# A change to a kernel

A Trainium2 kernel in raw Bass. Each change is traced through the code before it is run; then its result is given, and at the end why.

## The inputs

From the reference program:

~~~python
kernel_name = 'mk_xattn_ffn_d1_seqx_r8_4cdfe2'
~~~

The reference program's inputs, by name, type and shape:

~~~text
x: float32 [8, 128, 128]
ctx_1024: float32 [8, 128, 128]
L0_xattn_igate_w: float32 [8, 384]
L0_xattn_igate_b: float32 [8]
L0_xattn_fgate_w: float32 [8, 384]
L0_xattn_fgate_b: float32 [8]
L0_xattn_ln_scale: float32 [128]
L0_ffn_expert_tokens: float32 [8, 128]
L0_ffn_W1: float32 [8, 128, 512]
L0_ffn_b1: float32 [8, 512]
L0_ffn_W2: float32 [8, 512, 512]
L0_ffn_b2: float32 [8, 512]
L0_ffn_W3: float32 [8, 512, 128]
L0_ffn_b3: float32 [8, 128]
~~~

## The kernel

This version passes the check below. Parts that the changes do not touch are left out, as marked.

~~~python
from collections import namedtuple
from contextlib import ExitStack
import numpy as np
import concourse.bass as bass
from concourse import mybir
F32 = mybir.dt.float32
F32R = mybir.dt.float32r
BF16 = mybir.dt.bfloat16
F16 = mybir.dt.float16
I32 = mybir.dt.int32
U32 = mybir.dt.uint32
ALU = mybir.AluOpType
ACT = mybir.ActivationFunctionType
AX = mybir.AxisListType
B, S, D = 8, 128, 128
NH = 8
DH = D // NH
BH = B * NH
NE = 8
HID = 512
MC = HID // 128
T = B * S
# ... lines 23 to 25 left out
MAIN = 320
CHUNKS = 9
GAP = 3 * 128 - MAIN
# ... lines 29 to 35 stand in the diff
STEPS = (CHUNKS - 3) // RC
LAYER = {1: slice(0, HID), 2: slice(HID, HID + MC * HID), 3: slice(HID + MC * HID, HID + MC * HID + MC * D)}
WCOLS = HID + MC * HID + MC * D
def build(nc, x, ctx, igw, igb, fgw, fgb, lns, et, W1, b1, W2, b2, W3, b3, out):
    es = ExitStack()
    with es:
        def sb(name, shape, dt=F32):
            return es.enter_context(nc.sbuf_tensor(name, shape, dt))
        def sem(name):
            return es.enter_context(nc.semaphore(name))
        xnd = nc.dram_tensor("xn_rows", (T + PAD, D), F32, kind="Internal").ap()
        wraw = sb("wraw", [128, NE, WCOLS])
        whi = [sb("whi0", [128, WCOLS], F32R)]
        wlo = [sb("wlo0", [128, WCOLS], F32R)]
        identf = sb("identf", [128, 128])
        identb = sb("identb", [128, 128], BF16)
# ... lines 52 to 58 stand in the diff
        tokval = sb("tokval", [128, B])
        padval = sb("padval", [128, NC // 3, 3])
        ebase = sb("ebase", [128, NE])
        zrow = sb("zrow", [128, D])
        ones64 = sb("ones64", [BH, S])
# ... lines 64 to 70 stand in the diff
        b3h = sb("b3h", [128, NE])
        ohk = sb("ohk", [128, B, 2, NE])
        maskb = sb("maskb", [128, B, NE], BF16)
# ... lines 74 to 80 stand in the diff
        sl = sb("sl", [128, B, 2])
        slf = sb("slf", [128, B, 2])
        cf = sb("cf", [128, B, 2])
        rf = sb("rf", [128, B, 2])
        padterm = sb("padterm", [128, NC])
        ids = sb("ids", [128, NC], U32)
        cntf = sb("cntf", [128, 1])
        cnti = sb("cnti", [128, 1], I32)
# ... lines 89 to 93 left out
        def at(name, shape, dt=F32):
            return attn.enter_context(nc.sbuf_tensor(name, shape, dt))
# ... lines 96 to 108 left out
        um = at("um", [128, S])
# ... lines 110 to 113 left out
        qbd = at("qbd", [128, 2, NH, S])
        dec = at("dec", [128, 2, NH, S])
# ... lines 116 to 118 left out
        den = at("den", [128, 2, 2, NH])
        rden = at("rden", [128, 2, 2, NH])
        gates = ExitStack()
        def gt(name, shape, dt=F32):
            return gates.enter_context(nc.sbuf_tensor(name, shape, dt))
# ... lines 124 to 126 left out
        logf = gt("logf", [BH, S])
        lsum = gt("lsum", [BH, S])
        cm = gt("cm", [BH, S])
# ... lines 130 to 132 left out
        hn = at("hn", [128, 2, 2, D])
        hl = at("hl", [128, 2, 2, D])
        st2 = at("st2", [128, 2, 2, 6])
# ... lines 136 to 152 stand in the diff
        whi.append(sb("whi1", [128, WCOLS], F32R))
        wlo.append(sb("wlo1", [128, WCOLS], F32R))
        xg = sb("xg", [128, 2, 3, D])
        xhi = sb("xhi", [128, MAIN], F32R)
        xlo = sb("xlo", [128, MAIN], F32R)
# ... lines 158 to 164 left out
        ys = sb("ys", [128, 2, 3, D])
        bank = [es.enter_context(nc.psum_tensor(f"bank{i}", [128, 512], F32)) for i in range(8)]
        names = """
# ... lines 168 to 179 stand in the diff
        r_l2 r_gelu2 r_g2h r_g2l r_l3 r_yT r_y r_ys r_added
        """.split()
# ... lines 182 to 184 left out
        gathered = [s.gathered0, s.gathered1]
# ... lines 186 to 190 left out
        def most_tokens(engine):
            engine.wait_ge(s.cnti_done, 1)
            return engine.value_load(cnti[0:1, 0:1], min_val=0, max_val=T)
        def qk_bank(b, half):
            return bank[(2 * b + half) % 3]
# ... lines 196 to 208 stand in the diff
            half = B // 2
            for i in range(2):
                sp.dma_start(xs[:, i * half:(i + 1) * half, :],
                             x[i * half:(i + 1) * half].rearrange("b s d -> s b d")).then_inc(x_in[i], 16)
                sp.dma_start(cs_in[:, i * half:(i + 1) * half, :],
# ... lines 214 to 221 stand in the diff
                    for q in range(3):
                        sp.wait_ge(s.part_done, q + 1)
                        sp.dma_start(RH[3 * NH + q:3 * NH + q + 1, :, :], parts[BH:128, q, :]).then_inc(s.max_in, 16)
                    sp.wait_ge(s.lt_ones, 1)
                    sp.dma_start(LT[0:3 * NH, 0, :], parts[0:NH, :, :]).then_inc(s.lt0_in, 16)
# ... lines 227 to 245 left out
        def _(pool):
# ... lines 247 to 296 left out
            g.memset(trib[:], 1.0).then_inc(s.const_zero, 1)
            g.memset(zrow[:], 0.0).then_inc(s.const_zero, 1)
            g.memset(prefb[:, 0, :], 0.0).then_inc(s.const_zero, 1)
# ... lines 300 to 306 stand in the diff
            g.iota(tokval[:], pattern=[[S, B]], base=-2 * T, channel_multiplier=1,
                   allow_small_or_imprecise_dtypes=True).then_inc(s.iota_done, 1)
            g.iota(padval[:], pattern=[[0, NC // 3], [128, 3]], base=-T, channel_multiplier=1,
# ... lines 310 to 316 left out
            def weights_lo(e, layer):
                hi, lo = ((s.whi1_done, s.wlo1_done), None, (s.whi3_done, s.wlo3_done))[layer - 1]
# ... lines 319 to 335 stand in the diff
                    make_qbd(2 * j + 2)
                if j >= 1:
                    rsqrt(rs2, ve2, s.ve2_done, s.rs2_done, j - 1)
                if j + 1 < NP:
# ... lines 340 to 354 stand in the diff
                    col = CHUNKS * e + c
                    g.indirect_dma_start(out=xg[0:n, e % 2, c, :], out_offset=None, in_=xnd,
                                         in_offset=bass.IndirectOffsetOnAxis(ap=ids[0:n, col:col + 1], axis=0))\
                        .then_inc(gathered[e % 2], 16)
            def scatter(e):
# ... lines 360 to 362 left out
                for c in range(3):
# ... lines 364 to 367 left out
                    g.indirect_dma_start(out=out, out_offset=bass.IndirectOffsetOnAxis(ap=ids[0:n, col:col + 1], axis=0),
                                         in_=ys[0:n, e % 2, c, :], in_offset=None, compute_op=ALU.add)\
                        .then_inc(s.added, 16)
# ... lines 371 to 382 stand in the diff
                if e >= 1:
# ... lines 384 to 415 left out
        def _(act):
# ... lines 417 to 445 left out
            def weights_hi(e, layer, pieces=range(MC)):
# ... lines 447 to 452 left out
                for a_ in [c.start + HID * k for k in (pieces if layer == 2 else (0,))]:
                    a.activation(whi[e % 2][:, a_:a_ + HID], wraw[:, e, a_:a_ + HID], ACT.Copy).then_inc(done, 1)
            def decay(b):
                if b >= 2:
                    act.wait_ge(s.pv_ps, b - 1)
                for half in range(2):
                    act.wait_ge(s.arg_ps, 2 * b + half + 1)
# ... lines 460 to 472 stand in the diff
                    weights_hi(0, 1)
                elif j < NP:
# ... lines 475 to 481 left out
                elif j < NP:
# ... lines 483 to 489 stand in the diff
                for m in ms:
                    act.wait_ge(psd, MC * e + m + 1)
                    if e >= 1:
                        act.wait_ge(split, MC * (e - 1) + m + 1)
                    a.activation(dst[:, m, :], bank[m][:, 0:MAIN], ACT.Gelu,
                                 bias=smt[:, col + MC * e + m:col + MC * e + m + 1]).then_inc(done, 1)
            def scale_y(e):
# ... lines 497 to 501 left out
                if e == NE - 1:
                    for c in range(3):
                        cols = slice(128 * c, min(128 * c + 128, MAIN))
                        a.activation(yT[:, cols], bank[4][:, cols], ACT.Identity, bias=b3h[:, e:e + 1], scale=0.5)\
                            .then_inc(s.yT_done, 1)
# ... lines 507 to 516 stand in the diff
                if e >= 1:
# ... lines 518 to 541 left out
        def _(dve):
# ... lines 543 to 560 left out
            def gate_part(c):
                return gwt[:].rearrange("p (g h c) -> p g h c", g=2, c=3)[:, :, :, c]\
                    .unsqueeze(1).to_broadcast([128, B, 2, NH])
            for gg in range(2):
# ... lines 565 to 582 stand in the diff
            dve.wait_ge(s.softplus_done, 1)
            v.scalar_tensor_tensor(out=logf[:], in0=fgt[:], scalar=0.0, in1=nabs[:], op0=ALU.min, op1=ALU.subtract)\
# ... lines 585 to 597 stand in the diff
            v.tensor_copy(parts[:, 0, :], um[:]).then_inc(s.part_done, 1)
            dve.wait_ge(s.part_done, 1)
            v.tensor_tensor(um1[:], um[:], parts[:, 0, :], ALU.subtract).then_inc(s.um1_done, 1)
# ... lines 601 to 615 left out
            def normalise_and_route(j, r):
# ... lines 617 to 619 left out
                if norm:
                    pv = pv_bank[p][:, 0:2 * NH * (DH + 1)].rearrange("p (i h c) -> p i h c", i=2, c=DH + 1)
# ... lines 622 to 679 stand in the diff
                    for i in range(2):
                        v.scalar_tensor_tensor(out=hl[:, p, i, :], in0=hn[:, p, i, :], scalar=mv2[:, 2 * j + i, 0:1],
                                               in1=lnsb[:], op0=ALU.subtract, op1=ALU.mult).then_inc(s.hl_done, 1)
                if route:
                    dve.wait_ge(s.cf_done, r + 1)
                    v.scalar_tensor_tensor(out=rf[:, pair, :], in0=cf[:, pair, :], scalar=-128.0, in1=sl[:, pair, :],
# ... lines 686 to 696 stand in the diff
                p = j % 2
# ... lines 698 to 704 left out
                if choose:
                    pair = slice(2 * c, 2 * c + 2)
# ... lines 707 to 713 left out
                if choose:
                    for i in range(2):
                        dve.wait_ge(s.top_done, 2 * c + i + 1)
                        v.max_index(topi[:, 2 * c + i, :], top[:, 2 * c + i, :], score_bank(c)[:, 256 + 8 * i:264 + 8 * i])\
                            .then_inc(s.topi_done, 1)
                if res:
# ... lines 720 to 736 stand in the diff
                        .then_inc(s.mask_done, 1)
                    dve.wait_ge(s.mask_done, c + 1)
                    for b in (2 * c, 2 * c + 1):
                        if b >= 1:
                            dve.wait_ge(s.pref_done, b)
                        v.tensor_tensor(prefb[:, b + 1, :], prefb[:, b, :], maskb[:, b, :], ALU.add).then_inc(s.pref_done, 1)
            def norm2(j):
                dve.wait_ge(s.rs3_done, j + 1)
                for b in (2 * j, 2 * j + 1):
                    v.tensor_scalar(xn[:, b, :], x2[:, b, :], mv3[:, b, 0:1], rs3[:, b:b + 1], ALU.subtract, ALU.mult)\
                        .then_inc(s.xn_done, 1)
# ... lines 748 to 787 stand in the diff
                def low(m):
                    dve.wait_ge(hd, MC * e + m + 1)
                    v.tensor_tensor(gl[:, m, :], g[:, m, :], gh[:, m, :].bitcast(F32), ALU.subtract).then_inc(ld, 1)
                for m in ms:
                    dve.wait_ge(gd, MC * e + m + 1)
                    v.tensor_copy(gh[:, m, :], g[:, m, :]).then_inc(hd, 1)
# ... lines 794 to 805 stand in the diff
                if e == NE - 1:
                    for c in range(3):
                        dve.wait_ge(s.y_ps, e + 1 + c)
                        v.tensor_copy(ys[:, e % 2, c, :], y_bank(e, c)[:, 128 * c:128 * c + D]).then_inc(s.ys_done, 1)
# ... lines 810 to 823 stand in the diff
                if e >= 1:
# ... lines 825 to 864 left out
        def _(pe):
            t = nc.tensor
            def keep_warm(n, scratch=bank[2]):
                for _ in range(n):
                    t.matmul(scratch[:], onesb[:], onesb[:].unsqueeze(1).to_broadcast([128, 4, 128]), start=True, stop=True)
# ... lines 870 to 891 left out
            for b in range(B):
                if b % 4 == 0:
                    pe.wait_ge(s.qT_done, b // 4 + 1)
# ... lines 895 to 901 stand in the diff
                    if 2 * b + half >= 3:
                        pe.wait_ge(s.cw_done, 2 * b + half - 2)
                    t.matmul(qk_bank(b, half)[:], cT[:, b, :],
                             qbd[:, b % 2, half * 4:half * 4 + 4, :].rearrange("p h t -> p (h t)"),
                             start=True, stop=True).then_inc(s.qk_ps, 1)
# ... lines 907 to 923 left out
            def values(b):
# ... lines 925 to 928 left out
                for h in range(NH):
                    pe.wait_ge(s.cw_done, 2 * b + h // 4 + 1)
                    c = (DH + 1) * (NH * (b % 2) + h)
                    last = t.matmul(pv_bank[b // 2 % 2][:, c:c + DH + 1], cw[:, b % 2, h, :], v1[:, b, h, :],
# ... lines 933 to 952 stand in the diff
                if j == 0:
# ... lines 954 to 978 stand in the diff
                if j == 0:
                    keep_warm(WARM["gate scans"])
                    pe.wait_ge(s.em_done, 1)
                    pe.wait_ge(s.smt_done, 1)
                    t.transpose(misc[:, 0:BH], em[:], identf[0:BH, 0:BH]).then_inc(s.emT_ps, 1)
# ... lines 984 to 996 left out
            values(B - 1)
# ... lines 998 to 1014 stand in the diff
                last.then_inc(s.xT_ps, 1)
            def product(dst, e, layer, m, ks, ahi, alo, ready=None):
                p = e % 2
                n = 0
                for k in range(ks):
                    if ready is not None:
                        ready(k)
                    for w, act_ in ((whi, ahi), (wlo, ahi), (whi, alo)):
                        last = t.matmul(dst, wcol(w, p, layer, k, m), act_(k), start=(n == 0), stop=(n == 3 * ks - 1))
                        n += 1
                return last
            def layer1(e):
                pe.wait_ge(s.xlo_done, e + 1)
                pe.wait_ge(s.wlo1_done, e + 1)
                for m in range(MC):
                    if e >= 1:
                        pe.wait_ge(s.gelu2_done, MC * (e - 1) + m + 1)
                    product(bank[m][:, 0:MAIN], e, 1, m, 1, lambda k: xhi[:], lambda k: xlo[:]).then_inc(s.l1_ps, 1)
            def layer2(e):
                def ready(k):
                    pe.wait_ge(s.wlo2_done, MC * e + k + 1)
                    pe.wait_ge(s.g1l_done, MC * e + k + 1)
# ... lines 1037 to 1044 stand in the diff
                def ready(k):
                    pe.wait_ge(s.g2l_done, MC * e + k + 1)
# ... lines 1047 to 1051 left out
            def y_transpose(e):
# ... lines 1053 to 1055 left out
                for c in range(3):
                    if e == NE - 1:
                        pe.wait_ge(s.yT_done, e + 1 + c)
                    n = min(128, MAIN - 128 * c)
# ... lines 1060 to 1068 stand in the diff
                if e + 1 < NE:
                    layer1(e + 1)
# ... lines 1071 to 1074 left out
            with pe.If(most > MAIN):
                with pe.Fori(0, NE) as e:
                    for c in range(STEPS):
                        n = STEPS * e + c + 1
                        pe.wait_ge(s.r_gathered, 16 * RC * n)
                        for j in range(RC):
                            last = t.transpose(bank[5][:, 128 * j:128 * j + 128], xg[:, 0, j, :], identf[:])
# ... lines 1082 to 1085 left out
                        for m in range(MC):
                            last = product(bank[m][:, 0:REST], 0, 1, m, 1, lambda k: xhi[:, 0:REST], lambda k: xlo[:, 0:REST])
# ... lines 1088 to 1118 left out
~~~

## The check

Each version is built for the chip and then run in the instruction-level simulator with its race detector on. The run must end, and the outputs must be finite and agree with the reference within bounds. A version can fail by a data race, a semaphore race, a deadlock, NaN or inf, wrong values, a read of memory that it has not written, or a refusal by the build. The simulator fills memory that was never written with NaN and refuses most reads of bytes that still belong to an earlier tile.

## Change 1, to the kernel above

~~~diff
--- before.py
+++ after.py
@@ -29,7 +29,7 @@
 PLACES = CHUNKS * 128
 RC = 2
 REST = RC * 128
-WARM = {"inputs": 8, "gate weights": 2, "gate scans": 8, "gate rows": 14, "last choice": 6, "token lists": 14, "first split": 5}
+WARM = {"inputs": 8, "gate weights": 2, "gate scans": 8, "gate rows": 14, "last choice": 2}
 PAD = 3 * 128
 ROUND = 1.5 * 2.0 ** 23
 NC = NE * CHUNKS
@@ -52,7 +52,7 @@
         negb = sb("negb", [128, 128], BF16)
         trib = sb("trib", [128, 128], BF16)
         onesb = sb("onesb", [128, 128], BF16)
-        iota = sb("iota", [128, 128])
+        places = sb("places", [128, MAIN])
         iotab = sb("iotab", [128, 128], F16)
         hmask = sb("hmask", [128, NH])
         minus_half = sb("minus_half", [128, NH])
@@ -64,7 +64,10 @@
         onecol = sb("onecol", [128, 1])
         gw = sb("gw", [48, 128])
         gwt = sb("gwt", [128, 48])
-        sm = sb("sm", [80, 128])
+        sm = sb("sm", [72, 128])
+        ets = sb("ets", [NE, D])
+        etsum = sb("etsum", [NE, 1])
+        selv = sb("selv", [128, 2, B])
         smt = sb("smt", [128, 80])
         gbias = sb("gbias", [128, 1])
         lnsb = sb("lnsb", [128, D])
@@ -74,7 +77,6 @@
         prefb = sb("prefb", [128, B + 1, NE], BF16)
         top = sb("top", [128, B, 8])
         topi = sb("topi", [128, B, 8], U32)
-        topf = sb("topf", [128, B, 2])
         beyond = sb("beyond", [128, 2, NE])
         place = sb("place", [128, 2, NE])
         placed = sb("placed", [128, 2, 2, NE])
@@ -136,17 +138,18 @@
         mv2 = at("mv2", [128, B, 2])
         ve2 = at("ve2", [128, B])
         rs2 = at("rs2", [128, B])
+        mark = ExitStack()
+        wq = mark.enter_context(nc.sbuf_tensor("wq", [128, B * (BH * 2 + NH)], F32))
+        wc = mark.enter_context(nc.sbuf_tensor("wc", [128, B * (BH * 2 + NH)], F32))
+        mark.close()
         x2 = at("x2", [128, B, D])
         st3 = at("st3", [128, 2, 2, 6])
         mv3 = at("mv3", [128, B, 2])
         ve3 = at("ve3", [128, B])
         rs3 = at("rs3", [128, B])
         xn = qn
-        xnT = at("xnT", [128, 2, S])
-        mark = ExitStack()
-        wq = mark.enter_context(nc.sbuf_tensor("wq", [128, B * (BH * 2 + NH)], F32))
-        wc = mark.enter_context(nc.sbuf_tensor("wc", [128, B * (BH * 2 + NH)], F32))
-        mark.close()
+        x2T = at("x2T", [128, 2, S])
+        sel = [qbd[:].rearrange("p i h t -> p (i h t)"), dec[:].rearrange("p i h t -> p (i h t)")]
         ohb = at("ohb", [128, 2 * B, 128], F16)
         oha = at("oha", [128, 2 * B, NC], F16)
         attn.close()
@@ -168,12 +171,12 @@
         gw_in gw_T gwt_done x_in0 x_in1 ctx_in0 ctx_in1 small_in bias_in w_in0 w_in1 w_in2 w_in3 w_in4 w_in5 w_in6 w_in7
         ones_done const_zero const_done iota_done ve1_done rs1_done st1_done mv1_done qn_done sm_T smt_done b3h_done
         qT_ps cT_ps qT_done cT_done wq_zero wpad_done v1_done gates_ps
-        fgt_done nabs_done expn_done softplus_done logf_done lsum_done u_done cm_done mld_done um_done em_done
+        fgt_done nabs_done expn_done softplus_done logf_done scan_done mld_done um_done em_done
         um1_done part_done emT_ps max_in lt0_in lt1_in lt_in emT_done emTe_done delta_done rh_done lt_ones
-        qbd_done qk_ps arg_ps dec_done cw_done pv_ps den1_done den2_done den_done rden_done hn_done st2_done mv2_done
+        qbd_done qk_ps arg_ps dec_done cw_done pv_ps den_done hn_done st2_done mv2_done
         ve2_done rs2_done hl_done x2_done st3_done mv3_done ve3_done rs3_done xn_done xnT_ps xnT_done score_ps
-        top_done topi_done topf_done oh_done mask_done pref_done rank_ps beyond_done place_done base_done placed_done
-        sl_done slf_done cf_done rf_done ohb_pool oha_pool onehots_dve lists_ps padterm_done ids_done cnt_done cnti_done
+        top_done topi_done et_sum et_done selv_done sel_abs sel0_act sel1_pool sel_dve sel0_ps sel1_ps oh_done mask_done pref_done rank_ps beyond_done place_done placing_done
+        cf_done rf_done oha_pool onehots_dve lists_ps padterm_done ids_done cnt_done cnti_done
         xn_out x2_out gathered0 gathered1 whi1_done whi2_done whi3_done wlo1_done wlo2_done wlo3_done xT_ps xhi_done xlo_done l1_ps gelu1_done g1h_done
         g1l_done l2_ps gelu2_done g2h_done g2l_done l3_ps yT_done y_ps ys_done added
         r_turn r_whi r_wlo r_ids r_bias r_gathered r_xT r_xhi r_xlo r_l1 r_gelu1 r_g1h r_g1l
@@ -196,13 +199,19 @@
         arg_bank = bank[3:5]
         pv_bank = bank[5:7]
         misc = bank[7]
-        lists_bank = bank[0]
+        lists_bank = bank[7]
         def xnT_bank(j):
             return misc if j < B // 2 - 2 else bank[1]
         def y_bank(e, c):
             return bank[6] if e < NE - 1 else bank[c]
         def score_bank(j):
             return misc if j < B // 2 - 2 else bank[2]
+        def rank_cols(j):
+            return slice(288 + 2 * NE * (j % 2), 288 + 2 * NE * (j % 2 + 1))
+        def chosen(x, b):
+            return sel[x][:, MAIN * (b % 6):MAIN * (b % 6) + MAIN]
+        def x_bank(e):
+            return bank[6] if e == 1 else bank[5]
         block = es.enter_context(nc.Block())
         @block.sync
         def _(sp):
@@ -214,8 +223,9 @@
                              ctx[i * half:(i + 1) * half].rearrange("b s d -> s b d")).then_inc(ctx_in[i], 16)
             for lo, rows, src in ((0, NE * MC, b1.rearrange("e (m p) -> (e m) p", p=128)),
                                   (32, NE * MC, b2.rearrange("e (m p) -> (e m) p", p=128)),
-                                  (64, NE, b3), (72, NE, et)):
+                                  (64, NE, b3)):
                 sp.dma_start(sm[lo:lo + rows, :], src).then_inc(s.small_in, 16)
+            sp.dma_start(ets[:], et).then_inc(s.small_in, 16)
             sp.wait_ge(s.small_in, 16 * 4)
             for e in range(NE):
                 if e == 2:
@@ -300,7 +310,7 @@
             pool.wait_ge(s.const_zero, 11)
             g.affine_select(out=trib[:], in_=trib[:], compare_op=ALU.is_gt, fill=0.0, base=0,
                             pattern=[[1, 128]], channel_multiplier=-1).then_inc(s.const_done, 1)
-            g.iota(iota[:], pattern=[[1, 128]], base=0, channel_multiplier=0,
+            g.iota(places[:], pattern=[[1, MAIN]], base=1, channel_multiplier=0,
                    allow_small_or_imprecise_dtypes=True).then_inc(s.iota_done, 1)
             g.iota(iotab[:], pattern=[[1, 128]], base=0, channel_multiplier=0,
                    allow_small_or_imprecise_dtypes=True).then_inc(s.iota_done, 1)
@@ -319,17 +329,18 @@
                 c = LAYER[layer]
                 pool.wait_ge(hi, e + 1)
                 g.tensor_tensor(wlo[e % 2][:, c], wraw[:, e, c], whi[e % 2][:, c].bitcast(F32), ALU.subtract).then_inc(lo, 1)
-            def rows_onehot(j):
-                pool.wait_ge(s.rf_done, j + 1)
-                for b in (2 * j, 2 * j + 1):
-                    for k in range(2):
-                        g.tensor_scalar(ohb[:, 2 * b + k, :], iotab[:], rf[:, b, k:k + 1], None, ALU.is_equal)\
-                            .then_inc(s.ohb_pool, 1)
-            def chunks_onehot(j):
-                for b in (2 * j, 2 * j + 1):
-                    for k in range(2):
-                        g.tensor_scalar(oha[:, 2 * b + k, :], iotab[:, 0:NC], cf[:, b, k:k + 1], tokval[:, b:b + 1],
-                                        ALU.is_equal, ALU.mult).then_inc(s.oha_pool, 1)
+            def onehots(b):
+                pool.wait_ge(s.rf_done, b // 2 + 1)
+                for n in range(2):
+                    g.tensor_scalar(ohb[:, 2 * b + n, :], iotab[:], rf[:, b, n:n + 1], None, ALU.is_equal)\
+                        .then_inc(s.oha_pool, 1)
+                    g.tensor_scalar(oha[:, 2 * b + n, :], iotab[:, 0:NC], cf[:, b, n:n + 1], tokval[:, b:b + 1],
+                                    ALU.is_equal, ALU.mult).then_inc(s.oha_pool, 1)
+            def choose_rows(b):
+                if b == 0:
+                    pool.wait_ge(s.pv_ps, B)
+                pool.wait_ge(s.selv_done, 2 * (b // 2) + 2)
+                g.tensor_scalar(chosen(1, b), places[:], selv[:, 1, b:b + 1], None, ALU.is_equal).then_inc(s.sel1_pool, 1)
             NP = B // 2
             for j in range(NP + 1):
                 if j + 1 < NP:
@@ -340,15 +351,15 @@
                     make_qbd(2 * j + 3)
                 if j >= 1:
                     rsqrt(rs3, ve3, s.ve3_done, s.rs3_done, j - 1)
-                if j >= NP - 1:
-                    rows_onehot(j - NP + 1)
                 if j == 2:
                     weights_lo(0, 1)
-            chunks_onehot(0)
-            chunks_onehot(1)
+            for b in range(6):
+                choose_rows(b)
+            for b in range(6):
+                onehots(b)
             weights_lo(0, 3)
             def gather(e):
-                if e >= 2:
+                if e >= 4:
                     pool.wait_ge(s.xT_ps, e - 1)
                 for c in range(3):
                     n = min(128, MAIN - 128 * c)
@@ -371,12 +382,11 @@
             pool.wait_ge(s.ids_done, 1)
             pool.wait_ge(s.xn_out, 16 * (B + 1))
             pool.wait_ge(s.x2_out, 16 * (B + 1))
-            gather(0)
-            gather(1)
+            gather(2)
             for e in range(NE):
                 if e + 1 < NE:
                     weights_lo(e + 1, 1)
-                if e + 2 < NE:
+                if 1 <= e and e + 2 < NE:
                     gather(e + 2)
                 if e + 1 < NE:
                     weights_lo(e + 1, 3)
@@ -460,13 +470,22 @@
                     a.activation(dec[:, b % 2, half * 4:half * 4 + 4, :],
                                  arg_bank[half][:].rearrange("p (h t) -> p h t", t=S), ACT.Exp).then_inc(s.dec_done, 1)
             NP = B // 2
-            for j in range(NP + 2):
+            def keep_x2T(j):
+                act.wait_ge(s.xnT_ps, j + 1)
+                a.activation(x2T[:], xnT_bank(j)[:, 0:2 * S].rearrange("p (i t) -> p i t", t=S), ACT.Copy)\
+                    .then_inc(s.xnT_done, 1)
+            def choose_rows(b):
+                if b == 0:
+                    act.wait_ge(s.qk_ps, 2 * B)
+                act.wait_ge(s.selv_done, 2 * (b // 2) + 1)
+                a.activation(chosen(0, b), places[:], ACT.Abs, bias=selv[:, 0, b:b + 1], scale=-1.0).then_inc(s.sel_abs, 1)
+                act.wait_ge(s.sel_abs, b + 1)
+                a.activation(chosen(0, b), chosen(0, b), ACT.Relu, bias=1.0, scale=-1.0).then_inc(s.sel0_act, 1)
+            for j in range(NP):
                 if j < NP:
                     decay(2 * j)
                 if j >= 2:
-                    act.wait_ge(s.xnT_ps, j - 1)
-                    a.activation(xnT[:], xnT_bank(j - 2)[:, 0:2 * S].rearrange("p (i t) -> p i t", t=S), ACT.Copy)\
-                        .then_inc(s.xnT_done, 1)
+                    keep_x2T(j - 2)
                 if j == 0:
                     select_heads(5)
                 elif j == 1:
@@ -483,7 +502,15 @@
                     weights_hi(0, 2, [2 * j - 2])
                 if j == 1:
                     select_heads(7)
+            choose_rows(0)
+            choose_rows(1)
+            choose_rows(2)
+            choose_rows(3)
+            keep_x2T(NP - 2)
             a.preload_act_table(ACT.Gelu)
+            keep_x2T(NP - 1)
+            choose_rows(4)
+            choose_rows(5)
             def gelu(e, layer, ms=range(MC)):
                 psd, done, split, dst, col = ((s.l1_ps, s.gelu1_done, s.g1l_done, g1, 0),
                                               (s.l2_ps, s.gelu2_done, s.g2l_done, g2, 32))[layer - 1]
@@ -507,10 +534,8 @@
                     return
                 a.activation(yT[:], bank[4][:, 0:MAIN], ACT.Identity, bias=b3h[:, e:e + 1], scale=0.5)\
                     .then_inc(s.yT_done, 1)
-            act.wait_ge(s.ids_done, 1)
+            gelu(0, 1)
             act.wait_ge(s.xn_out, 16 * (B + 1))
-            act.wait_ge(s.x2_out, 16 * (B + 1))
-            gelu(0, 1)
             for e in range(NE):
                 if e + 1 < NE:
                     weights_hi(e + 1, 1)
@@ -565,18 +590,23 @@
                 v.tensor_copy(padded(wq)[:, :, gg, :], gate_part(0)[:, :, gg, :]).then_inc(s.wpad_done, 1)
                 v.tensor_tensor(padded(wc)[:, :, gg, :], gate_part(1)[:, :, gg, :], gate_part(2)[:, :, gg, :],
                                 ALU.add).then_inc(s.wpad_done, 1)
+            dve.wait_ge(s.small_in, 16 * 4)
+            v.tensor_reduce(etsum[:], ets[:], axis=AX.X, op=ALU.add).then_inc(s.et_sum, 1)
             for b in range(B):
                 if b % 4 == 0:
                     dve.wait_ge(s.rs1_done, b // 4 + 1)
                 v.tensor_scalar(qn[:, b, :], xs[:, b, :], mv1[:, b, 0:1], rs1[:, b:b + 1], ALU.subtract, ALU.mult)\
                     .then_inc(s.qn_done, 1)
+            dve.wait_ge(s.et_sum, 1)
+            v.scalar_tensor_tensor(out=ets[:], in0=etsum[:].to_broadcast([NE, D]), scalar=-1.0 / D, in1=ets[:],
+                                   op0=ALU.mult, op1=ALU.add).then_inc(s.et_done, 1)
             dve.wait_ge(s.gates_ps, 1)
             dve.wait_ge(s.bias_in, 48)
             v.tensor_scalar(fgt[:], pv_bank[0][BH:128, 0:S], gbias[BH:128, :], None, ALU.add).then_inc(s.fgt_done, 1)
             dve.wait_ge(s.fgt_done, 1)
             v.scalar_tensor_tensor(out=nabs[:], in0=fgt[:], scalar=-1.0, in1=fgt[:], op0=ALU.mult, op1=ALU.min)\
                 .then_inc(s.nabs_done, 1)
-            dve.wait_ge(s.sm_T, 1)
+            dve.wait_ge(s.sm_T, 2)
             v.tensor_copy(smt[:], misc[:, 128:208]).then_inc(s.smt_done, 1)
             dve.wait_ge(s.smt_done, 1)
             v.tensor_scalar(b3h[:], smt[:, 64:72], 0.5, None, ALU.mult).then_inc(s.b3h_done, 1)
@@ -585,13 +615,13 @@
                 .then_inc(s.logf_done, 1)
             dve.wait_ge(s.logf_done, 1)
             dve.wait_ge(s.const_zero, 6)
-            v.tensor_tensor_scan(lsum[:], ones64[:], logf[:], 0.0, ALU.mult, ALU.add).then_inc(s.lsum_done, 1)
-            dve.wait_ge(s.lsum_done, 1)
+            v.tensor_tensor_scan(lsum[:], ones64[:], logf[:], 0.0, ALU.mult, ALU.add).then_inc(s.scan_done, 1)
+            dve.wait_ge(s.scan_done, 1)
             v.scalar_tensor_tensor(out=um[0:BH, :], in0=pv_bank[0][0:BH, 0:S], scalar=gbias[0:BH, :], in1=lsum[:],
-                                   op0=ALU.add, op1=ALU.subtract).then_inc(s.u_done, 1)
-            dve.wait_ge(s.u_done, 1)
-            v.tensor_tensor_scan(cm[:], um[0:BH, :], um[0:BH, :], -3e38, ALU.max, ALU.max).then_inc(s.cm_done, 1)
-            dve.wait_ge(s.cm_done, 1)
+                                   op0=ALU.add, op1=ALU.subtract).then_inc(s.scan_done, 1)
+            dve.wait_ge(s.scan_done, 2)
+            v.tensor_tensor_scan(cm[:], um[0:BH, :], um[0:BH, :], -3e38, ALU.max, ALU.max).then_inc(s.scan_done, 1)
+            dve.wait_ge(s.scan_done, 3)
             v.tensor_scalar(um[BH:128, :], cm[:], -1.0, None, ALU.mult).then_inc(s.um_done, 1)
             v.tensor_tensor(mld[:], cm[:], lsum[:], ALU.add).then_inc(s.mld_done, 1)
             dve.wait_ge(s.um_done, 1)
@@ -622,58 +652,57 @@
                     floor = emTe[:, 2 * NH * j:2 * NH * (j + 1)].rearrange("p (i h) -> p i h", h=NH)
                     dve.wait_ge(s.pv_ps, 2 * j + 2)
                     v.scalar_tensor_tensor(out=den1[:, p, :, :], in0=pv[:, :, :, DH], scalar=EPS_NORMALIZER, in1=floor,
-                                           op0=ALU.add, op1=ALU.max).then_inc(s.den1_done, 1)
+                                           op0=ALU.add, op1=ALU.max).then_inc(s.den_done, 1)
                     v.tensor_scalar(den2[:, p, :, :], pv[:, :, :, DH], -1.0, EPS_NORMALIZER, ALU.mult, ALU.add)\
-                        .then_inc(s.den2_done, 1)
+                        .then_inc(s.den_done, 1)
                 if route:
                     pair = slice(2 * r, 2 * r + 2)
-                    rk = misc[:, 288:288 + 2 * NE].rearrange("p (i e) -> p i e", e=NE)
+                    rk = misc[:, rank_cols(r)].rearrange("p (i e) -> p i e", e=NE)
                     dve.wait_ge(s.rank_ps, r + 1)
                     v.tensor_scalar(beyond[:], rk, float(MAIN), float(GAP), ALU.is_ge, ALU.mult).then_inc(s.beyond_done, 1)
                 if norm:
-                    dve.wait_ge(s.den1_done, j + 1)
-                    dve.wait_ge(s.den2_done, j + 1)
+                    dve.wait_ge(s.den_done, 4 * j + 2)
                     v.tensor_tensor(den[:, p, :, :], den1[:, p, :, :], den2[:, p, :, :], ALU.max).then_inc(s.den_done, 1)
                 if route:
                     dve.wait_ge(s.beyond_done, r + 1)
                     v.tensor_tensor(beyond[:], beyond[:], rk, ALU.add).then_inc(s.place_done, 1)
                 if norm:
-                    dve.wait_ge(s.den_done, j + 1)
-                    v.reciprocal(rden[:, p, :, :], den[:, p, :, :]).then_inc(s.rden_done, 1)
+                    dve.wait_ge(s.den_done, 4 * j + 3)
+                    v.reciprocal(rden[:, p, :, :], den[:, p, :, :]).then_inc(s.den_done, 1)
                 if route:
                     dve.wait_ge(s.place_done, r + 1)
                     v.tensor_tensor(place[:], beyond[:], ebase[:].unsqueeze(1).to_broadcast([128, 2, NE]), ALU.add)\
-                        .then_inc(s.base_done, 1)
+                        .then_inc(s.placing_done, 1)
                 if norm:
-                    dve.wait_ge(s.rden_done, j + 1)
+                    dve.wait_ge(s.den_done, 4 * j + 4)
                     v.tensor_tensor(hn[:, p, :, :].rearrange("p i (h c) -> p (i h) c", c=DH),
                                     pv.rearrange("p i h c -> p (i h) c")[:, :, 0:DH],
                                     rden[:, p, :, :].rearrange("p i h -> p (i h)").unsqueeze(2)
                                     .to_broadcast([128, 2 * NH, DH]), ALU.mult).then_inc(s.hn_done, 1)
                 if route:
-                    dve.wait_ge(s.base_done, r + 1)
+                    dve.wait_ge(s.placing_done, 4 * r + 1)
                     v.tensor_tensor(placed[:], ohk[:, pair, :, :], place[:].unsqueeze(2).to_broadcast([128, 2, 2, NE]),
-                                    ALU.mult).then_inc(s.placed_done, 1)
+                                    ALU.mult).then_inc(s.placing_done, 1)
                 if norm:
                     dve.wait_ge(s.hn_done, j + 1)
                     for i in range(2):
                         v.bn_stats(st2[:, p, i, :], hn[:, p, i, :]).then_inc(s.st2_done, 1)
                 if route:
-                    dve.wait_ge(s.placed_done, r + 1)
-                    v.tensor_reduce(sl[:, pair, :], placed[:], axis=AX.X, op=ALU.add).then_inc(s.sl_done, 1)
+                    dve.wait_ge(s.placing_done, 4 * r + 2)
+                    v.tensor_reduce(sl[:, pair, :], placed[:], axis=AX.X, op=ALU.add).then_inc(s.placing_done, 1)
                 if norm:
                     for i in range(2):
                         dve.wait_ge(s.st2_done, 2 * j + i + 1)
                         v.bn_aggr(mv2[:, 2 * j + i, :], st2[:, p, i, :]).then_inc(s.mv2_done, 1)
                 if route:
-                    dve.wait_ge(s.sl_done, r + 1)
+                    dve.wait_ge(s.placing_done, 4 * r + 3)
                     v.tensor_scalar(slf[:, pair, :], sl[:, pair, :], 1.0 / 128, -63.5 / 128, ALU.mult, ALU.add)\
-                        .then_inc(s.slf_done, 1)
+                        .then_inc(s.placing_done, 1)
                 if norm:
                     dve.wait_ge(s.mv2_done, 2 * j + 2)
                     v.tensor_scalar_add(ve2[:, 2 * j:2 * j + 2], mv2[:, 2 * j:2 * j + 2, 1], EPS_LN).then_inc(s.ve2_done, 1)
                 if route:
-                    dve.wait_ge(s.slf_done, r + 1)
+                    dve.wait_ge(s.placing_done, 4 * r + 4)
                     v.tensor_scalar(cf[:, pair, :], slf[:, pair, :], ROUND, -ROUND, ALU.add, ALU.add)\
                         .then_inc(s.cf_done, 1)
                 if norm:
@@ -686,11 +715,22 @@
                                            op0=ALU.mult, op1=ALU.add).then_inc(s.rf_done, 1)
             def onehots(b):
                 dve.wait_ge(s.rf_done, b // 2 + 1)
-                for k in range(2):
-                    v.tensor_scalar(ohb[:, 2 * b + k, :], iotab[:], rf[:, b, k:k + 1], None, ALU.is_equal)\
+                for n in range(2):
+                    v.tensor_scalar(ohb[:, 2 * b + n, :], iotab[:], rf[:, b, n:n + 1], None, ALU.is_equal)\
                         .then_inc(s.onehots_dve, 1)
-                    v.tensor_scalar(oha[:, 2 * b + k, :], iotab[:, 0:NC], cf[:, b, k:k + 1], tokval[:, b:b + 1],
+                    v.tensor_scalar(oha[:, 2 * b + n, :], iotab[:, 0:NC], cf[:, b, n:n + 1], tokval[:, b:b + 1],
                                     ALU.is_equal, ALU.mult).then_inc(s.onehots_dve, 1)
+            def rows_wanted(r):
+                rk = misc[:, rank_cols(r)].rearrange("p (i e) -> p i e", e=NE)
+                dve.wait_ge(s.rank_ps, r + 1)
+                for x in range(2):
+                    v.scalar_tensor_tensor(out=selv[:, x, 2 * r:2 * r + 2], in0=rk[:, :, x], scalar=1.0,
+                                           in1=maskb[:, 2 * r:2 * r + 2, x], op0=ALU.add, op1=ALU.mult)\
+                        .then_inc(s.selv_done, 1)
+            def choose_rows(x, b):
+                dve.wait_ge(s.selv_done, 2 * (b // 2) + x + 1)
+                dve.wait_ge((s.sel0_ps, s.sel1_ps)[x], b - 5)
+                v.tensor_scalar(chosen(x, b), places[:], selv[:, x, b:b + 1], None, ALU.is_equal).then_inc(s.sel_dve, 1)
             def residual_and_choose(j, c):
                 res = 0 <= j < NP
                 choose = 0 <= c < NP
@@ -720,17 +760,13 @@
                     for i in range(2):
                         dve.wait_ge(s.st3_done, 2 * j + i + 1)
                         v.bn_aggr(mv3[:, 2 * j + i, :], st3[:, p, i, :]).then_inc(s.mv3_done, 1)
-                if choose:
-                    dve.wait_ge(s.topi_done, 2 * c + 2)
-                    v.tensor_copy(topf[:, pair, :], topi[:, pair, 0:2]).then_inc(s.topf_done, 1)
                 if res:
                     dve.wait_ge(s.mv3_done, 2 * j + 2)
                     v.tensor_scalar_add(ve3[:, 2 * j:2 * j + 2], mv3[:, 2 * j:2 * j + 2, 1], EPS_LN).then_inc(s.ve3_done, 1)
                 if choose:
-                    dve.wait_ge(s.topf_done, c + 1)
-                    v.tensor_tensor(ohk[:, pair, :, :].rearrange("p b k e -> p (b k) e"),
-                                    iota[:, 0:NE].unsqueeze(1).to_broadcast([128, 4, NE]),
-                                    topf[:, pair, :].rearrange("p b k -> p (b k)").unsqueeze(2).to_broadcast([128, 4, NE]),
+                    dve.wait_ge(s.topi_done, 2 * c + 2)
+                    v.tensor_tensor(ohk[:, pair, :, :], iotab[:, 0:NE].unsqueeze(1).unsqueeze(1).to_broadcast([128, 2, 2, NE]),
+                                    topi[:, pair, 0:2].unsqueeze(3).to_broadcast([128, 2, 2, NE]),
                                     ALU.is_equal).then_inc(s.oh_done, 1)
                     dve.wait_ge(s.oh_done, c + 1)
                     v.tensor_tensor(maskb[:, pair, :], ohk[:, pair, 0, :], ohk[:, pair, 1, :], ALU.add)\
@@ -748,40 +784,57 @@
             NP = B // 2
             for j in range(NP):
                 weigh(2 * j)
+                if j >= 3:
+                    rows_wanted(j - 3)
                 if j >= 1:
                     normalise_and_route(j - 1, j - 3)
                 weigh(2 * j + 1)
                 if j >= 1:
                     residual_and_choose(j - 1, j - 2)
                     norm2(j - 1)
+            rows_wanted(1)
             normalise_and_route(NP - 1, NP - 3)
+            def weights_lo2(e, ks=range(MC)):
+                for k in ks:
+                    dve.wait_ge(s.whi2_done, MC * e + k + 1)
+                    c = slice(HID + k * HID, HID + (k + 1) * HID)
+                    v.tensor_tensor(wlo[e % 2][:, c], wraw[:, e, c], whi[e % 2][:, c].bitcast(F32), ALU.subtract)\
+                        .then_inc(s.wlo2_done, 1)
+            weights_lo2(0, range(0, 1))
             residual_and_choose(NP - 1, NP - 2)
             norm2(NP - 1)
-            normalise_and_route(-1, NP - 2)
-            onehots(B - 4)
+            weights_lo2(0, range(1, 3))
             residual_and_choose(-1, NP - 1)
-            onehots(B - 3)
-            dve.wait_ge(s.rank_ps, NP)
-            v.tensor_reduce(cntf[:], misc[:, 320:320 + NE], axis=AX.X, op=ALU.max).then_inc(s.cnt_done, 1)
-            normalise_and_route(-1, NP - 1)
-            onehots(B - 2)
-            onehots(B - 1)
-            dve.wait_ge(s.cnt_done, 1)
-            v.tensor_copy(cnti[:], cntf[:]).then_inc(s.cnti_done, 1)
-            lists = lists_bank[:, 0:NC]
-            dve.wait_ge(s.lists_ps, 1)
-            v.scalar_tensor_tensor(out=padterm[:], in0=lists, scalar=0.0, in1=padval[:].rearrange("p a c -> p (a c)"),
-                                   op0=ALU.is_equal, op1=ALU.mult).then_inc(s.padterm_done, 1)
-            dve.wait_ge(s.padterm_done, 1)
-            v.scalar_tensor_tensor(out=ids[:], in0=lists, scalar=float(2 * T), in1=padterm[:], op0=ALU.add, op1=ALU.add)\
-                .then_inc(s.ids_done, 1)
+            rows_wanted(2)
+            rows_wanted(3)
+            choose_rows(0, 6)
+            choose_rows(0, 7)
+            choose_rows(1, 6)
+            choose_rows(1, 7)
+            def list_tokens():
+                normalise_and_route(-1, NP - 2)
+                dve.wait_ge(s.rank_ps, NP)
+                v.tensor_reduce(cntf[:], misc[:, 320:320 + NE], axis=AX.X, op=ALU.max).then_inc(s.cnt_done, 1)
+                normalise_and_route(-1, NP - 1)
+                onehots(B - 2)
+                onehots(B - 1)
+                dve.wait_ge(s.cnt_done, 1)
+                v.tensor_copy(cnti[:], cntf[:]).then_inc(s.cnti_done, 1)
+            def read_lists():
+                lists = lists_bank[:, 384:384 + NC]
+                dve.wait_ge(s.lists_ps, 1)
+                v.scalar_tensor_tensor(out=padterm[:], in0=lists, scalar=0.0, in1=padval[:].rearrange("p a c -> p (a c)"),
+                                       op0=ALU.is_equal, op1=ALU.mult).then_inc(s.padterm_done, 1)
+                dve.wait_ge(s.padterm_done, 1)
+                v.scalar_tensor_tensor(out=ids[:], in0=lists, scalar=float(2 * T), in1=padterm[:], op0=ALU.add, op1=ALU.add)\
+                    .then_inc(s.ids_done, 1)
             def split_x(e):
                 dve.wait_ge(s.xT_ps, e + 1)
                 if e >= 1:
                     dve.wait_ge(s.l1_ps, MC * e)
-                v.tensor_copy(xhi[:], bank[5][:, 0:MAIN]).then_inc(s.xhi_done, 1)
+                v.tensor_copy(xhi[:], x_bank(e)[:, 0:MAIN]).then_inc(s.xhi_done, 1)
                 dve.wait_ge(s.xhi_done, e + 1)
-                v.tensor_tensor(xlo[:], bank[5][:, 0:MAIN], xhi[:].bitcast(F32), ALU.subtract).then_inc(s.xlo_done, 1)
+                v.tensor_tensor(xlo[:], x_bank(e)[:, 0:MAIN], xhi[:].bitcast(F32), ALU.subtract).then_inc(s.xlo_done, 1)
             def split_g(e, layer, ms=range(MC)):
                 gd, hd, ld, g, gh, gl = ((s.gelu1_done, s.g1h_done, s.g1l_done, g1, g1h, g1l),
                                          (s.gelu2_done, s.g2h_done, s.g2l_done, g2, g2h, g2l))[layer - 1]
@@ -794,12 +847,6 @@
                     if m > ms[0]:
                         low(m - 1)
                 low(ms[-1])
-            def weights_lo2(e, ks=range(MC)):
-                for k in ks:
-                    dve.wait_ge(s.whi2_done, MC * e + k + 1)
-                    c = slice(HID + k * HID, HID + (k + 1) * HID)
-                    v.tensor_tensor(wlo[e % 2][:, c], wraw[:, e, c], whi[e % 2][:, c].bitcast(F32), ALU.subtract)\
-                        .then_inc(s.wlo2_done, 1)
             def rows_y(e):
                 if e >= 2:
                     dve.wait_ge(s.added, 48 * (e - 1))
@@ -810,14 +857,17 @@
                     return
                 dve.wait_ge(s.y_ps, e + 1)
                 v.tensor_copy(ys[:, e % 2, :, :], bank[6][:, 0:384].rearrange("p (c d) -> p c d", d=D)).then_inc(s.ys_done, 1)
-            weights_lo2(0)
             split_x(0)
+            weights_lo2(0, range(3, 4))
             split_g(0, 1)
+            list_tokens()
             for e in range(NE):
                 more = e + 1 < NE
                 if more:
                     weights_lo2(e + 1, range(0, 3))
                 split_g(e, 2, range(0, 1))
+                if e == 0:
+                    read_lists()
                 if more:
                     split_x(e + 1)
                 split_g(e, 2, range(1, 2))
@@ -895,7 +945,9 @@
                 last = gate_logits(wq, qT, b)
             last.then_inc(s.gates_ps, 1)
             pe.wait_ge(s.small_in, 16 * 4)
-            t.transpose(misc[:, 128:208], sm[:], identf[0:80, 0:80]).then_inc(s.sm_T, 1)
+            t.transpose(misc[:, 128:200], sm[:], identf[0:72, 0:72]).then_inc(s.sm_T, 1)
+            pe.wait_ge(s.et_done, 1)
+            t.transpose(misc[:, 200:208], ets[:], identf[0:NE, 0:NE]).then_inc(s.sm_T, 1)
             def logits(b):
                 pe.wait_ge(s.qbd_done, b + 1)
                 for half in range(2):
@@ -933,20 +985,24 @@
                                     start=True, stop=True)
                 last.then_inc(s.pv_ps, 1)
             def xn_transpose(j):
-                pe.wait_ge(s.xn_done, 2 * j + 2)
+                pe.wait_ge(s.x2_done, 2 * j + 2)
                 if j == 0:
                     pe.wait_ge(s.emT_done, 1)
                 elif j < NP - 2:
                     pe.wait_ge(s.topi_done, 2 * j)
+                if j == NP - 2:
+                    pe.wait_ge(s.cw_done, 2 * B)
+                if j == NP - 1:
+                    pe.wait_ge(s.xnT_done, j)
                 for i in range(2):
-                    last = t.transpose(xnT_bank(j)[:, i * S:(i + 1) * S], xn[:, 2 * j + i, :], identf[:])
+                    last = t.transpose(xnT_bank(j)[:, i * S:(i + 1) * S], x2[:, 2 * j + i, :], identf[:])
                 last.then_inc(s.xnT_ps, 1)
             def scores(j):
                 pe.wait_ge(s.xnT_done, j + 1)
-                if 1 <= j < NP - 2:
-                    pe.wait_ge(s.place_done, j)
+                if j == NP - 1:
+                    pe.wait_ge(s.topi_done, 2 * j)
                 for i in range(2):
-                    last = t.matmul(score_bank(j)[:, 256 + 8 * i:264 + 8 * i], xnT[:, i, :], smt[:, 72:80], start=True, stop=True)
+                    last = t.matmul(score_bank(j)[:, 256 + 8 * i:264 + 8 * i], x2T[:, i, :], smt[:, 72:80], start=True, stop=True)
                 last.then_inc(s.score_ps, 1)
             def ranks(j):
                 pe.wait_ge(s.pref_done, 2 * j + 2)
@@ -954,25 +1010,38 @@
                     pe.wait_ge(s.const_done, 7)
                 if j < NP - 3:
                     pe.wait_ge(s.xnT_done, j + 2)
+                if j >= 2:
+                    pe.wait_ge(s.place_done, j - 1)
                 pair = slice(2 * j, 2 * j + 2)
-                t.matmul(misc[:, 288:288 + 2 * NE], trib[:], maskb[:, pair, :].rearrange("p b e -> p (b e)"),
+                t.matmul(misc[:, rank_cols(j)], trib[:], maskb[:, pair, :].rearrange("p b e -> p (b e)"),
                          start=True, stop=False)
-                last = t.matmul(misc[:, 288:288 + 2 * NE], onesb[:], prefb[:, pair, :].rearrange("p b e -> p (b e)"),
+                last = t.matmul(misc[:, rank_cols(j)], onesb[:], prefb[:, pair, :].rearrange("p b e -> p (b e)"),
                                 start=False, stop=True)
                 if j == B // 2 - 1:
                     last = t.matmul(misc[:, 320:320 + NE], onesb[:], prefb[:, B, :], start=True, stop=True)
                 last.then_inc(s.rank_ps, 1)
-            def lists(j):
-                for i in range(4):
-                    n = 4 * j + i
-                    if j < 2:
-                        pe.wait_ge(s.oha_pool, n + 1)
-                    else:
-                        pe.wait_ge(s.onehots_dve, 2 * (n - 8) + 2)
-                    last = t.matmul(lists_bank[:, 0:NC], ohb[:, n, :], oha[:, n, :],
+            def lists(b):
+                if b < 6:
+                    pe.wait_ge(s.oha_pool, 4 * b + 4)
+                else:
+                    pe.wait_ge(s.onehots_dve, 4 * (b - 6) + 4)
+                for n in range(2 * b, 2 * b + 2):
+                    last = t.matmul(lists_bank[:, 384:384 + NC], ohb[:, n, :], oha[:, n, :],
                                     start=(n == 0), stop=(n == 2 * B - 1))
-                if j == B // 2 - 1:
+                if b == B - 1:
                     last.then_inc(s.lists_ps, 1)
+            def gather_rows(x, b):
+                if b < 6:
+                    pe.wait_ge((s.sel0_act, s.sel1_pool)[x], b + 1)
+                else:
+                    pe.wait_ge(s.sel_dve, 2 * x + b - 5)
+                if x == 0 and b == 0:
+                    pe.wait_ge(s.hn_done, NP - 1)
+                if x == 1 and b == 0:
+                    pe.wait_ge(s.hn_done, NP)
+                pe.wait_ge(s.xn_done, b + 1)
+                last = t.matmul(x_bank(x)[:, 0:MAIN], xn[:, b, :], chosen(x, b), start=(b == 0), stop=(b == B - 1))
+                last.then_inc(s.xT_ps if b == B - 1 else (s.sel0_ps, s.sel1_ps)[x], 1)
             NP = B // 2
             for j in range(NP):
                 logits(2 * j)
@@ -998,17 +1067,28 @@
             ranks(NP - 3)
             xn_transpose(NP - 2)
             scores(NP - 2)
+            for b in range(4):
+                gather_rows(0, b)
+            xn_transpose(NP - 1)
             keep_warm(WARM["last choice"], bank[3])
+            scores(NP - 1)
             ranks(NP - 2)
-            xn_transpose(NP - 1)
-            scores(NP - 1)
+            gather_rows(1, 0)
+            gather_rows(1, 1)
+            gather_rows(1, 2)
+            gather_rows(1, 3)
+            gather_rows(0, 4)
+            gather_rows(0, 5)
             ranks(NP - 1)
-            for j in range(NP):
-                lists(j)
+            gather_rows(1, 4)
+            gather_rows(1, 5)
+            gather_rows(0, 6)
+            gather_rows(0, 7)
+            gather_rows(1, 6)
+            gather_rows(1, 7)
             def x_transpose(e):
-                pe.wait_ge(gathered[e % 2], 48 * (e // 2 + 1))
-                if e >= 1:
-                    pe.wait_ge(s.xlo_done, e)
+                pe.wait_ge(gathered[e % 2], 48 * (e // 2))
+                pe.wait_ge(s.xlo_done, e)
                 for c in range(3):
                     n = min(128, MAIN - 128 * c)
                     last = t.transpose(bank[5][:, 128 * c:128 * c + n], xg[0:n, e % 2, c, :], identf[0:n, 0:n])
@@ -1037,8 +1117,11 @@
                 for m in range(MC):
                     product(bank[m][:, 0:MAIN], e, 2, m, MC, lambda k: g1h[:, k, :], lambda k: g1l[:, k, :],
                             ready if m == 0 else None).then_inc(s.l2_ps, 1)
-                    if m == 0 and e + 1 < NE:
+                    if m == 0 and 1 <= e and e + 1 < NE:
                         x_transpose(e + 1)
+                    if e == 0:
+                        for b in range(2 * m, 2 * m + 2):
+                            lists(b)
                     if m == 0 and e >= 1:
                         y_transpose(e - 1)
             def layer3(e):
@@ -1060,9 +1143,6 @@
                     last = t.transpose(y_bank(e, c)[0:n, 128 * c:128 * c + D], yT[:, 128 * c:128 * c + n], identf[:])
                     if c == 2 or e == NE - 1:
                         last.then_inc(s.y_ps, 1)
-            keep_warm(WARM["token lists"], bank[3])
-            x_transpose(0)
-            keep_warm(WARM["first split"], bank[7])
             layer1(0)
             for e in range(NE):
                 layer2(e)
~~~

### Trace

1. Hunks in order.
- `WARM` loses keys; `iota` becomes `places` [128,320], base 1; `sm` shrinks to 72 rows; `ets`, `etsum` and `selv` are added; `topf` goes.
- `wq`/`wc` now lie under `x2` onward; `x2T` replaces `xnT`; `sel` aliases `qbd` and `dec`.
- Semaphores merge: `scan_done`, `den_done`, `placing_done`. New ones are `selv_done`, `sel*` and `et_*`.
- `lists_bank` moves from bank 0 to bank 7 (which is `misc`); `rank_cols` has two halves; `x_bank` is 5 or 6.
- SP loads `et` separately. Pool builds one-hots for b<6 and `chosen(1,b)`; gathers start at expert 2.
- ACT gets `keep_x2T` and `choose_rows`, and drops its `ids_done` and `x2_out` waits.
- DVE gets `rows_wanted` and `choose_rows`; routing moves into `list_tokens`, after `split_g(0,1)`.
- PE transposes x2, gets `gather_rows`, issues `lists(b)` inside `layer2(0)`, and `scores` loses `place_done`.

2. `et` path. `sm` has 32+32+8 = 72 rows, transposed into `misc[:,128:200]`; `ets` goes to 200:208. Four small DMAs still give 64. DVE waits `sm_T` 2 before copying 128:208. Centring `et` makes x2·(et−mean) equal (x2−mean)·et, and the dropped factor `rs3` is positive, so the top-two order is kept. Closed.

3. Merged counters. `den_done` gains 4 per j: at j=0 waits 2,3,4; at j=3 waits 14,15,16. The increments all come from DVE, and each dependent op waits for its predecessor. `placing_done` gains 4 per r: waits 4r+1 to 4r+4. `scan_done` is 1,2,3. Closed.

4. Selection arithmetic. `selv` = (rank+1)·mask and `places` is 1..320. DVE and Pool use equality. ACT computes |v−p| and then relu(1−|v−p|), which is 1 at p=v and 0 at other integers; v=0 gives 0 because p≥1. The matmul `xn[:,b,:].T @ chosen` is [D,320], the layout `split_x` reads. Six slots take 1920 of 2048 floats. Closed.

5. Selection ordering. ACT overwrites `qbd` after `qk_ps` 16; Pool overwrites `dec` after `pv_ps` 8, which needs all the `cw_done`. Slot 0 is reused at b=6 after `sel*_ps` 1, slot 1 at b=7 after 2. PE waits `sel_dve` at 1,2 for x=0 and 3,4 for x=1, matching DVE's order. Bank 5 is taken after `hn_done` 3 (pair 2 was its last user), bank 6 after `hn_done` 4. Closed by those waits.

6. Expert inputs. `x_transpose(2)` waits `gathered[0]` 48, filled by `gather(2)`; e=3 waits 48 on the other; e=4 waits 96. `gather(4)` waits `xT_ps` 3, the transpose of expert 2. `y_transpose(0)` writes bank 6 after `layer1(1)` waited `xlo_done` 2, so `split_x(1)` has finished reading it. Closed.

7. Does a new cycle arise? PE reaches `gather_rows(0,4)` needing `selv_done` 5, hence `rank_ps` 3, issued earlier by `ranks(NP-2)`. `ranks(3)` needs `pref_done` 8, which DVE reaches before `rows_wanted(3)`. `lists(4)` needs `rf_done` 3 from `list_tokens`, behind `split_g(0,1)`, which needs only layer 1. `lists(7)` needs DVE one-hots from the same function, before `split_g(0,2)`. No cycle is seen.

8. Aliasing of late buffers. `ohb` and `oha` are now live during `layer2(0)`, while `g1`, `g1h` and others allocated after `attn.close()` are written. The offsets depend on left-out allocations, as does x2 against `g2`. `whi1` is safe: `gelu(0,1)` waits `l1_ps`, issued after all `gather_rows`, and ACT then still waits `xn_out` for the stores of `xn`. The rest cannot be decided from the printed lines.

9. Bank 7: is each PE write ordered against DVE reads? The Trainium skill's PSUM page says two engines on one bank and quadrant collide even at disjoint columns, so different columns do not close this. In the old code `scores(1)` waited `place_done` 1. It writes `misc[:,256:272]` while rank 0 sits at 288:304, so that wait separated bank users, not bytes. It also shows that old `ranks(0)` preceded `scores(1)`; the left-out loop is not altered by the diff.

10. Now `scores(1)` waits only `xnT_done` 2, which `ranks(0)` had already awaited. After `rank_ps` 1, DVE runs `rows_wanted(0)`, reading `rk[:, :, x]` from bank 7, then `beyond` and `place`. PE may issue `scores(1)` into bank 7 at that time. No printed wait orders them.

11. `ranks(3)` waits `pref_done` 8 and `place_done` 2. `gather_rows(0,4)` and `(0,5)` before it order it after the x=0 read of `rows_wanted(2)`. The x=1 read from bank 7 is not ordered by them. `gather_rows(1,4)`, which would need it, comes after `ranks(3)`. A second unordered pair.

12. `lists(0)` in `layer2(0)` writes `lists_bank[:, 384:384 + NC]`, bank 7, after `oha_pool` 4. That needs `rf_done` 1, from route 0, long before. The m=0 product needs `g1l_done` 4, the last op of `split_g(0,1)`. DVE then enters `list_tokens` and reads bank 7 for rank 2, `cntf` and rank 3. `lists(0)` to `lists(3)` have no wait covering those reads; `lists(4)` waits `rf_done` 3 through Pool, which does not cover `cntf` or rank 3. Formerly the lists used bank 0, apart from these reads.

13. Could accumulation flags also break? The lists group opens with `start` at n=0, and no other `start` touches bank 7 until n=15; `ranks(3)` precedes it. Closed.

14. Forecast. Arithmetic, counters and selection slots hold. Unordered TensorE writes against VectorE reads in bank 7 remain at `scores(1)`, at `ranks(3)` and at `lists(0..5)`; the first is met earliest, and the lists overlap spans the most reads. Whether the streams meet in time is not certain, and the aliasing in step 8 is open. A PSUM bank conflict is the likeliest failure.

Verdict before the run: it fails with a data race (chance of passing: 40 in 100).

### Result

The version failed with a data race.

~~~text
PsumBankConflict: PSUM bank conflict (core 0): DVE READ(bank7) and the earlier PE WRITE(bank7) both use PSUM bank 7, partitions 0-31, and nothing orders them: the earlier instruction is PE instruction #174 and engine DVE is only synchronized with PE instructions through #166.
Prior Instruction I-2336 :  PE Matmult out=[dt.float32@bank7_set+264:[[512, 128], [1, 8]]] in=[dt.float32@smt_set+72:[[80, 128], [1, 8]], dt.float32@x2T_set+128:[[256, 128], [1, 128]]] start_tensor_calc=True stop_tensor_calc=True tile_size=(128, 128) tile_position=(0, 0)  update:S[score_ps]++1
Current Instruction I-1254 : DVE TensorScalarPtr wait:S[rank_ps]>=1 out=[dt.float32@selv_set:[[16, 128], [1, 2]]] in=[dt.float32@bank7_set+288:[[512, 128], [8, 2]], 1, dt.bfloat16@maskb_set:[[64, 128], [8, 2]]] op0=AluOpType.add reverse0=False op1=AluOpType.mult reverse1=False apply_transpose=False is_tensor_scalar_addr=False is_scalar_tensor_tensor=True is_tensor_tensor_scan=False negate_second_output=False  update:S[selv_done]++1
~~~

## Trying a fix

Step 10 found this fault: PE #174, `scores(1)` writing bank 7 at 264, is unordered against `rows_wanted(0)` reading at 288 on DVE, which knows PE through #166. Restore its `place_done` wait, and guard `ranks(3)` and `lists(0)` from steps 11 and 12.

~~~diff
--- before.py
+++ after.py
@@ -1000,4 +1000,6 @@
             def scores(j):
                 pe.wait_ge(s.xnT_done, j + 1)
+                if 1 <= j < NP - 2:
+                    pe.wait_ge(s.place_done, j)
                 if j == NP - 1:
                     pe.wait_ge(s.topi_done, 2 * j)
@@ -1013,4 +1015,5 @@
                 if j >= 2:
                     pe.wait_ge(s.place_done, j - 1)
+                    pe.wait_ge(s.selv_done, 2 * j)
                 pair = slice(2 * j, 2 * j + 2)
                 t.matmul(misc[:, rank_cols(j)], trib[:], maskb[:, pair, :].rearrange("p b e -> p (b e)"),
@@ -1022,4 +1025,6 @@
                 last.then_inc(s.rank_ps, 1)
             def lists(b):
+                if b == 0:
+                    pe.wait_ge(s.place_done, B // 2)
                 if b < 6:
                     pe.wait_ge(s.oha_pool, 4 * b + 4)
~~~

`place_done` 1 follows all rank 0 reads, `selv_done` 6 both reads of `rows_wanted(2)`, and `place_done` 4 every read in `list_tokens`, `cntf` included. Each awaited DVE operation needs only PE work issued earlier, so no cycle is seen. The late-buffer aliasing of step 8 stays open and could hide a second race; that is the main weight against a pass. Chance of passing: 77 in 100.

The patched version passed the check.

The run passes with the three waits together, so the pair in the message is ordered; the waits in `ranks` and `lists` were not tested alone, and the patched version was not run on a chip. The patch cures the fault. At j=2 the `selv_done` 4 wait adds nothing, since `pref_done` 6 already covers it. Given up is the overlap of `scores(1)` with the rank 0 reads, of `ranks(3)` with the second read of `rows_wanted(2)`, and of `lists(0)` with the bank 7 reads in `list_tokens`, each with the PE work issued after it. The printed code shows no further place to mend.

## Why change 1 failed

The deciding rule is on the Trainium skill's PSUM page: two engines must not use one bank and quadrant at once, whatever the address. Before the change, the `place_done` wait in `scores` kept rank 0's DVE reads apart from the next score matmuls.

A chip is exposed too: the page reports `PSUM_COLLISION` and wrong read data when the accesses overlap. Whether they overlap here is not run.

The trace in hindsight. The forecast was right. Steps 9 and 10 decided it, with the very pair in the message.

Steps 11 and 12 named two more unordered pairs, which the message does not reach. The patched version orders both, `ranks(3)` behind `selv_done` 6 and `lists(0)` behind `place_done` 4, but no run tested either pair alone. Step 9 inferred the order of `ranks(0)` before `scores(1)` across a left-out loop; the message bears it out. Step 8 rested on left-out allocations; the patch changes no SBUF buffer and the patched version passes, which settles the aliasing for the patched version in the simulator only.

To carry over. When a change removes a wait, or adds or moves an access to a PSUM bank, check it against every access by another engine to the same bank and 32-partition quadrant, because disjoint columns do not separate two engines.
